# A change to a kernel

A Trainium2 kernel in raw Bass. Each change is traced through the code before it is run; then its result is given, and at the end why.

## The inputs

The reference program's inputs, by name, type and shape:

~~~text
x: float32 [64, 64, 256]
cond_1024: float32 [64, 256]
mask_Bx1x1xS_ff0: float32 [64, 1, 1, 64]
L0_cond_c_attn_w: float32 [256, 768]
L0_cond_c_attn_b: float32 [768]
L0_cond_c_proj_w: float32 [256, 256]
L0_cond_c_proj_b: float32 [256]
L0_cond_uk_w: float32 [256, 256]
L0_cond_uk_b: float32 [256]
L0_cond_uv_w: float32 [256, 256]
L0_cond_uv_b: float32 [256]
L0_attn_Wq: float32 [256, 256]
L0_attn_bq: float32 [256]
L0_attn_Wk: float32 [256, 256]
L0_attn_bk: float32 [256]
L0_attn_Wv: float32 [256, 256]
L0_attn_bv: float32 [256]
L0_attn_gamma: float32 [256]
L0_attn_beta: float32 [256]
L0_cond2_Wx: float32 [256, 1024]
L0_cond2_Wh: float32 [256, 1024]
L0_cond2_b: float32 [1024]
L0_ffn_w_gate: float32 [704, 256]
L0_ffn_w_up: float32 [704, 256]
L0_ffn_w_down: float32 [256, 704]
~~~

## The kernel

This version passes the check below. Parts that the changes do not touch are left out, as marked.

~~~python
from contextlib import ExitStack
import concourse.bass as bass
from concourse import mybir
from concourse.alu_op_type import AluOpType as ALU
F32 = mybir.dt.float32
F16 = mybir.dt.float16
BF16 = mybir.dt.bfloat16
ACT = mybir.ActivationFunctionType
AX = mybir.AxisListType
B = 64
S = 64
D = 256
# ... lines 13 to 15 left out
BLK = 16
P = 128
C = D // P
NT = B * S // P
# ... lines 20 to 27 left out
BIAS_C = sum(n for _, n, _ in BIASES)
W_A = 32.0
W_P = 32.0
W_L = 16.0
# ... lines 32 to 45 left out
class Tile:
    def __init__(self, loop, b):
        self.loop, self.b, self.parity = loop, b, b % 2
    def number(self):
        return self.b if self.loop is None else self.loop * 2 + self.b
    def pair(self):
        return self.b // 2 if self.loop is None else self.loop + self.b // 2
    def count(self, nth=1, per=1, back=0):
        c = per * (self.b - back) + nth
        return c if self.loop is None else self.loop * (2 * per) + c
    def pair_count(self, back=0):
        c = 16 * (self.b // 2 - back + 1)
        return c if self.loop is None else self.loop * 16 + c
def after(eng, sem, value):
    if isinstance(value, int) and value <= 0:
        return
    eng.wait_ge(sem, value)
def pipeline(eng, depth, step, first=4):
    last = NT - 2
    def at(n):
        step([Tile(None, n - k) if 0 <= n - k < NT else None for k in range(depth)])
    for n in range(first):
        at(n)
    with eng.Fori(0, (last - first) // 2) as loop:
        for odd in range(2):
            step([Tile(loop, first + odd - k) for k in range(depth)])
    for n in range(last, NT + depth - 1):
        at(n)
def blocks(t, n, p=P):
    return t[0:p, 0:n].rearrange("p (b k) -> p b k", k=BLK)
def spread(t, n, p=P):
    return t[0:p, 0:n // BLK, None].to_broadcast([p, n // BLK, BLK])
class Fp4:
    STEPS = 6
    SCALED = 4
    def __init__(self, sb, name, n, room=None, small=None):
        self.n = n
        self.amax, self.inverse = small or (sb(f"{name}_amax", [P, n // BLK]), sb(f"{name}_inverse", [P, n // BLK]))
        self.scale = sb(f"{name}_scale", [P, n // BLK])
        self.value, self.magnet = room or (sb(f"{name}_value", [P, n]), sb(f"{name}_magnet", [P, n], BF16))
    def magnitude(self, act, n):
        return act.activation(self.magnet[:, 0:n], self.value[:, 0:n], ACT.Abs, scale=MAGIC)
    def round(self, dve, src, n, work, count, magnet_ready, ready_count, steps=range(1, STEPS + 1)):
        v, mag = self.value[:, 0:n], self.magnet[:, 0:n]
        nb = n // BLK
        src = src.rearrange("p (b k) -> p b k", k=BLK)
        run = {
            1: lambda: dve.tensor_reduce(self.amax[:, 0:nb], src, AX.X, ALU.max, apply_absolute_value=True),
            2: lambda: dve.tensor_scalar(self.scale[:, 0:nb], self.amax[:, 0:nb], 1.0 / 6.0, 1e-12, ALU.mult, ALU.max),
            3: lambda: dve.reciprocal(self.inverse[:, 0:nb], self.scale[:, 0:nb]),
            4: lambda: dve.scalar_tensor_tensor(out=blocks(self.value, n), in0=src, scalar=NUDGE,
                                                in1=spread(self.inverse, n), op0=ALU.mult, op1=ALU.mult),
            5: lambda: dve.scalar_tensor_tensor(out=v, in0=mag, scalar=1.25 * MAGIC, in1=v, op0=ALU.max, op1=ALU.subtract),
            6: lambda: dve.scalar_tensor_tensor(out=v, in0=mag, scalar=1.25 * MAGIC, in1=v, op0=ALU.max, op1=ALU.subtract),
# ... lines 100 to 109 left out
def program(nc, ctx, inp, out):
# ... lines 111 to 114 left out
    def sem(name):
        return ctx.enter_context(nc.semaphore(name))
    pair01 = ctx.enter_context(nc.psum_tensor("bank01", [P, 2 * 512], F32))
    bank2 = ctx.enter_context(nc.psum_tensor("bank2", [P, 512], F32))
    bank = [pair01[:, 0:512], pair01[:, 512:1024], bank2[:, :]]
    wide = ctx.enter_context(nc.psum_tensor("bank345", [P, 3 * 512], F32))
    bank += [wide[:, 512 * i:512 * i + 512] for i in range(3)]
    pair67 = ctx.enter_context(nc.psum_tensor("bank67", [P, 2 * 512], F32))
    bank += [pair67[:, 0:512], pair67[:, 512:1024]]
    o_ps = [bank[4 + e][:, 0:2 * (HD + 1) * (H // 2)].rearrange("p (h m n) -> p h m n", m=2, n=HD + 1) for e in range(2)]
    o_wide = wide[:, 512:1536].rearrange("p (e n) -> p e n", e=2)
    o_part = lambda m, n: o_wide[:, :, 0:2 * (HD + 1) * (H // 2)].rearrange("p e (h m n) -> p e h m n", m=2, n=HD + 1)[:, :, :, m, 0:n]
    o_total = o_wide[:, :, 0:2 * (HD + 1) * (H // 2)].rearrange("p e (h m n) -> p e h m n", m=2, n=HD + 1)[:, :, :, 0, HD]
    by_bank = lambda t: t.rearrange("p (e h) d -> p e h d", e=2)
    x_cols_pairs = x_columns.rearrange("(c p) (n r) -> n p c r", p=P, r=2 * P)
    x_pairs = x.rearrange("b s d -> (b s) d").rearrange("(n j p) d -> n p j d", j=2, p=P)
    mask_sides = mask.rearrange("(n e) u v s -> e n (u v s)", e=2)
    x1_dram = nc.dram_tensor("x1_rows", (B * S, D), F32, kind="Internal").ap()
    x1_tiles = x1_dram.rearrange("(n p) d -> n p d", p=P)
    x1_steps = x1_dram.rearrange("(b s) d -> s b d", s=S)
    out_steps = out.rearrange("b s d -> s b d")
    bias_dram = nc.dram_tensor("bias_rows", (3, 3 * D + 3 * D + G4), BF16, kind="Internal").ap()
    vimg_dram = nc.dram_tensor("image_values", (B, H * (HD + 1)), F32, kind="Internal").ap()
    vimg_sides = vimg_dram.rearrange("(n e) c -> e n c", e=2)
    ident = sb("ident", [P, P])
    ident16 = sb("ident16", [P, P], F16)
    head_mask = sb("head_mask", [P, P])
    head_col = sb("head_col", [P, P // HD])
    causal = sb("causal", [P, KEYS])
    ones_bf = sb("ones_bf", [96, P], BF16)
    neg_half = sb("neg_half", [P, 1])
# ... lines 146 to 172 left out
    x_in = sb("x_in", [P, C, 2 * P])
# ... lines 174 to 179 left out
    add_mask = sb("add_mask", [P, NT, KEYS])
# ... lines 181 to 187 left out
    onT16 = sb("onT16", [P, 2, D], F16)
# ... lines 189 to 191 left out
    k2 = sb("k2", [P, D])
    v2 = sb("v2", [P, C, P + 2])
# ... lines 194 to 206 left out
    x_res = sb("x_res", [P, 2, D])
# ... lines 208 to 216 left out
    lstm_bias_rows = x_in.rearrange("p c r -> p (c r)")
# ... lines 218 to 220 left out
    fp4_x = Fp4(sb, "x", D, small=(bank[2][:, 0:D // BLK], bank[2][:, D // BLK:2 * D // BLK]))
    fp4_h = Fp4(sb, "h", FF, (prob[:, :, :].rearrange("p h k -> p (h k)")[:, 0:FF],
                              qk16[:, :, :, :].rearrange("p h s d -> p (h s d)").bitcast(BF16)[:, 0:FF]), small=(wide[:, 2 * FF:2 * FF + FF // BLK], wide[:, 2 * FF + FF // BLK:2 * FF + 2 * FF // BLK]))
    xq = sb("xq", [P, D])
    xq_split = sb("xq_split", [P, 2, D], F16)
# ... lines 226 to 239 left out
    fp4_w = {k: Fp4(sb, f"w_{k}", FFC * D, (ffn_room[:, FFC * D * i:FFC * D * (i + 1)],
                                            hqT16[:, 0].rearrange("p a k n -> p (a k n)").bitcast(BF16)))
             for i, k in enumerate(FP4_JOBS)}
    names = """ident_zero v16_zero consts_pool consts_dve w_ps w_hi w_done bias_work bias_stored split_hi scaled_w ffn_ps ffn_hi ffn_done
        cond_ps img_ps img_work kimg_ps vimg_ready vimg_stored setup_done quant_w
        xT_hi xT_lo qk_ps qkv_ps qk_hi qk_again qk_split v_hi v_lo kimg_in
        mask_ready scores_ps masked max_ready shifted probs p_hi p_lo img_part pv_ps sp_passed pe_passed dve_passed
        o_copied o_seeded o_sums o_added o_norm onT_ps onT_hi onT_lo y_ps y_sb yT_ps yT_hi yT_lo q2_ps q2_sb kv2_ps k2_sb v2_sb
        kv_ps kv_masked ctx_ps den_ready den_inv ctx_div resid stats_ready mean_ready var_ready
        rstd_ready neg_ready offset_ready z_ready zg_ready xb_ready x1_ready x1_hi x1_lo x1T_in
        bias_in gates_ps sig_if sig_o tanh_g i_g cell_ready tanh_c h_ready h_hi h_lo
        hT_ps magnet_w magnet_x magnet_h up_sb quant_x xq_ready xq_hi xq_lo b_passed b_zero gate_ps up_ps gate_sig_ready gate_done hid_ready
        quant_h h_parts hq_hi hq_lo down_ps out_ready""".split()
    s = {name: sem(name) for name in names}
    x_loaded = sem("x_loaded")
    mask_loaded = sem("mask_loaded")
    vimg_loaded = sem("vimg_loaded")
    xres_loaded = sem("xres_loaded")
    hqT_in = [sem(f"hqT_in{i}") for i in range(2)]
    xqT_in = sem("xqT_in")
    x1_stored = [sem(f"x1_stored{i}") for i in range(2)]
    qkT_in = sem("qkT_in")
    pT_in = [sem(f"pT_in{e}") for e in range(2)]
    x1_loaded = [sem(f"x1_loaded{i}") for i in range(2)]
    out_stored = [sem(f"out_stored{i}") for i in range(2)]
    w_loaded = {k: sem(f"w_loaded_{k}") for k in ("img_b",) +
                ("attn", "proj", "wx", "wh", "wq", "wk", "wv", "uk", "uv", "gate", "up", "down", "small", "cond", "bias_cols", "lstm_rows",
                 "bias")}
    block = ctx.enter_context(nc.Block())
    rows = lambda w: w.rearrange("(c p) n -> p c n", p=P)
    JOBS = ["attn", "uk", "uv", "proj", "wq", "wk", "wv"]
    prob_room = prob[:, :, :].rearrange("p h k -> p (h k)")
# ... lines 272 to 275 left out
    for k in FP4_JOBS:
        raw_of[k] = fp4_w[k].value
    def raw(k, c, n):
        return raw_of[k][:, 0:c * n].rearrange("p (c n) -> p c n", c=c)
    def units(k):
# ... lines 281 to 284 left out
        if k in ("wq", "wk", "wv", "uk", "uv"):
# ... lines 286 to 291 left out
            else:
                at = D * ("wq", "wk", "wv").index(k)
                found.append((tr, ps, lin16[:, 0, :, at:at + D], lin16[:, 1, :, at:at + D], W_L))
# ... lines 295 to 328 left out
    def unit_source(eng, k, u, i_ps):
        if i_ps is None:
# ... lines 331 to 334 left out
    def ffn_units(t4, place):
        return FFN_AT.get((t4.b, place), []) if t4 and t4.loop is None else []
    FFN_AT = {(NT - 2, "outer"): range(0, 2), (NT - 2, "heads"): range(2, 4), (NT - 1, "outer"): range(4, 6),
              (NT - 1, "ctx"): range(6, 8), (NT - 1, "mean"): range(8, 10), (NT - 1, "end"): range(10, 12)}
    SCALE_AT = {1: "down", 3: "gate", 5: "up"}
    parts3 = ((0, 0), (0, 1), (1, 0))
    def mask_count(t):
        c = 32 * (t.b // 2 + 1)
        return c if t.loop is None else t.loop * 32 + c
    def hold(eng, sem, value, passed):
        if isinstance(value, int) and value <= 0:
            return
        eng.wait_ge(sem, value)
# ... lines 348 to 350 left out
    def out_count(t):
        c = 32 * (t.b // 2)
        return c if t.loop is None else t.loop * 32 + c
    def x_of(t):
        return x_in[:, :, P * t.parity:P * t.parity + P]
    def x_part(t, part):
        return xT16[:, t.parity, part, :].rearrange("p (c r) -> p c r", c=C)
    def lo_part(dve, dst, src, factor, high):
        return dve.scalar_tensor_tensor(out=dst, in0=src, scalar=factor, in1=high, op0=ALU.mult, op1=ALU.subtract)
    @block.sync
    def _(sp):
# ... lines 362 to 370 left out
        for (name, n, _), b in zip(BIASES, (attn_b, proj_b, bk, bv, lstm_b)):
# ... lines 372 to 383 left out
        sp.dma_start(x_in[:, :, :], x_cols_pairs[0]).then_inc(x_loaded, 16)
# ... lines 385 to 401 left out
                sp.dma_start(raw(k, FFC, D)[:, 0:FFC - 1, :],
                             w[0:P * (FFC - 1), :].rearrange("(c p) n -> p c n", p=P)).then_inc(w_loaded[k], 16)
                sp.dma_start(raw(k, FFC, D)[0:FFR, FFC - 1, :], w[P * (FFC - 1):FF, :]).then_inc(w_loaded[k], 16)
        def probs_turn(t, e):
            hold(sp, s["p_lo"], t.count(e + 1, 2), "sp_passed")
            hold(sp, s["pv_ps"], t.count(e + 1, 2, back=1), "sp_passed")
            r = slice(8 * e, 8 * e + 8)
            sp.dma_start_transpose(pT[:, r, :], p16[:, r].rearrange("p h i k -> p (h i k)")).then_inc(pT_in[e], 16)
        def image_values(t):
            hold(sp, s["img_part"], t.count(2, 2, back=2), "sp_passed")
            for b in range(2):
# ... lines 413 to 427 stand in the diff
                hold(sp, s["scores_ps"], t1.count(2, 2, back=1), "sp_passed")
                for b in range(2):
                    r = slice(64 * b, 64 * b + 64)
                    sp.dma_start_transpose(qkT[:, b, :, 0:S], qk16[r].rearrange("p h s d -> p (h s d)")).then_inc(qkT_in, 16)
                if t1.loop is None and t1.b == 0:
                    sp.wait_ge(s["vimg_ready"], 1)
                    sp.dma_start(vimg_dram, vimg_rows[:, :, :].rearrange("b h c -> b (h c)")).then_inc(s["vimg_stored"], 16)
# ... lines 435 to 448 stand in the diff
            sp.dma_start(lstm_bias_rows[B * h:B * h + B, :].rearrange("p (j u) -> p j u", j=4),
                         lstm_b.rearrange("(j h u) -> h j u", j=4, h=2)[h].partition_broadcast(B)).then_inc(w_loaded["lstm_rows"], 16)
        for q in range(2):
            sp.wait_ge(x1_stored[q], 16 * NT // 2)
        def step(tiles):
            _, t2, _, t4, t5 = tiles
            if t4:
                q = t4.parity
                after(sp, s["out_ready"], t4.count(back=2))
                if t4.loop is None and t4.b == 0:
                    sp.wait_ge(s["ffn_done"], len(ffn_plan))
                    sp.wait_ge(s["b_zero"], 1)
                for e in range(2):
                    sp.dma_start(x1_res[64 * e:64 * e + 64, q, :], x1_steps[t4.number() * 2 + e]).then_inc(x1_loaded[q], 16)
            if t2:
                hold(sp, s["xq_lo"], t2.count(), "b_passed")
                hold(sp, s["up_ps"], t2.count(back=1), "b_passed")
                for c in range(C):
                    sp.dma_start_transpose(xqT16[:, c, :, :].rearrange("p a (e b) -> p (a e) b", e=2),
                                           xq_split[64 * c:64 * c + 64, :, :].rearrange("p a n -> p (a n)")).then_inc(xqT_in, 16)
# ... lines 469 to 473 left out
            if t5:
                q = t5.parity
                sp.wait_ge(s["out_ready"], t5.count())
                for e in range(2):
                    sp.dma_start(out_steps[t5.number() * 2 + e], out_rows[64 * e:64 * e + 64, q, :]).then_inc(out_stored[q], 16)
        pipeline(sp, 5, step, first=6)
        for q in range(2):
            sp.wait_ge(out_stored[q], 16 * NT)
    @block.gpsimd
    def _(pool):
# ... lines 484 to 508 left out
        def shift(t, e):
            r = slice(8 * e, 8 * e + 8)
            pool.wait_ge(s["max_ready"], t.count(e + 1, 2))
            pool.tensor_tensor(prob[:, r, :], prob[:, r, :], row_max[:, r, None].to_broadcast([P, 8, KEYS]),
                               ALU.subtract).then_inc(s["shifted"], 1)
        def probs_lo(t, e):
            r = slice(8 * e, 8 * e + 8)
            pool.wait_ge(s["p_hi"], t.count(e + 1, 2))
            pool.tensor_tensor(p16[:, r, 1, :], prob[:, r, 0:S], p16[:, r, 0, :], ALU.subtract).then_inc(s["p_lo"], 1)
        def image_part(t, e):
            pool.wait_ge(s["probs"], t.count(e + 1, 2))
            if e == 0:
                pool.wait_ge(vimg_loaded, t.count(per=32, nth=32))
                after(pool, s["o_seeded"], t.count(back=2))
            weight = prob[:, 8 * e:8 * e + 8, S:KEYS].rearrange("p (s r) k -> p s r k", s=2)
            pool.tensor_tensor(halves(o_img[:, t.parity], e), halves(vimg_in[:, t.parity], e), weight.to_broadcast([P, 2, 4, HD + 1]),
                               ALU.mult).then_inc(s["img_part"], 1)
        def step(tiles):
            t1, t2, _, t4, t5 = tiles
            if t2:
                shift(t2, 0)
            if t1:
                after(pool, s["scores_ps"], t1.count(2, 2, back=1))
                pool.tensor_copy(qkT[:, :, H // 2:H, S:KEYS].rearrange("p b g o -> p g (b o)"),
                                 kimgT[:, :, bass.ds(t1.number() * 2, 2)]).then_inc(s["kimg_in"], 1)
            if t5:
                pool.wait_ge(s["mean_ready"], t5.count())
                after(pool, s["rstd_ready"], t5.count(back=1))
                after(pool, s["z_ready"], t5.count(back=1))
                pool.tensor_tensor(var_eps[:, :], mean_var[:, 1:2], eps_ln[:, :], ALU.add).then_inc(s["var_ready"], 1)
                pool.wait_ge(s["var_ready"], t5.count())
                pool.tensor_tensor(rstd[:, :], var_eps[:, :], neg_half[:, :], ALU.pow).then_inc(s["rstd_ready"], 1)
# ... lines 541 to 553 stand in the diff
                after(pool, x1_stored[t5.parity], t5.pair_count(back=1))
# ... lines 555 to 561 stand in the diff
                    k = SCALE_AT[t4.b]
                    f, n = FP4_JOBS.index(k), N_FP4[k]
                    pool.wait_ge(s["quant_w"], Fp4.STEPS * (f + 1))
                    pool.tensor_tensor(blocks(fp4_w[k].value, n), blocks(fp4_w[k].value, n), spread(fp4_w[k].scale, n),
                                       ALU.mult).then_inc(s["scaled_w"], 1)
                pool.wait_ge(s["ctx_div"], t4.count())
                pool.wait_ge(s["y_sb"], t4.count())
                after(pool, s["z_ready"], t4.count(back=1))
                pool.tensor_tensor(res_rows[:, :], ctx_rows[:, :], y_rows[:, t4.parity, :], ALU.add).then_inc(s["resid"], 1)
# ... lines 571 to 581 stand in the diff
                after(pool, s["hq_lo"], t4.count(back=1))
# ... lines 583 to 591 stand in the diff
                pool.wait_ge(s["h_parts"], t4.count(2, 2))
                after(pool, hqT_in[1], t4.count(per=16, nth=16, back=1))
                if t1:
                    pool.wait_ge(s["h_ready"], t1.count(2, 2))
                pool.tensor_tensor(blocks(hq_split[:, 1], FF), blocks(fp4_h.value, FF), spread(h_fine, FF),
                                   ALU.mult).then_inc(s["hq_lo"], 1)
        pipeline(pool, 4, step)
    @block.tensor
    def _(pe):
        pe.wait_ge(s["consts_pool"], 1)
        pe.wait_ge(w_loaded["cond"], 16)
        for c in range(C):
            last = pe.transpose(bank[6][:, B * c:B * c + B], cond_sb[:, P * c:P * c + P], ident[0:B, 0:B])
        last.then_inc(s["cond_ps"], 1)
        ps_units = [p for p in plan if p[3] is not None]
# ... lines 607 to 634 left out
        def bias(dst, name, lo, hi):
            pe.matmul(dst, ones_bf[:, :], bias_bf[name][:, lo:hi], start=True, stop=False, skip_group_check=True)
        def qk(t):
            pe.wait_ge(s["xT_lo"], t.count())
            if t.loop is None and t.b == 0:
# ... lines 640 to 645 left out
            product(bank[2], lambda a, c: xT16[:, t.parity, a, P * c:P * c + P], lambda b, c: attn16[:, b, c, 0:2 * D], False)\
                .then_inc(s["qk_ps"], 1)
        def v_twice(t, h):
# ... lines 649 to 652 left out
            for c in range(C):
                for a, b in parts3:
                    for copy in range(2):
                        last = pe.matmul(bank[3][64 * copy:64 * copy + 64, D * h:D * h + D],
                                         xT16[:, t.parity, a, P * c + 64 * h:P * c + 64 * h + 64], attn16[:, b, c, 2 * D:3 * D],
# ... lines 658 to 660 left out
        def scores(t, e):
            if e == 0:
                hold(pe, qkT_in, t.count(per=32, nth=32), "pe_passed")
# ... lines 664 to 672 left out
        def attend(t, e):
            pe.wait_ge(pT_in[e], t.count(per=16, nth=16))
# ... lines 675 to 677 left out
            for side in range(2):
                for r in range(4):
                    for b in range(2):
                        q = slice(64 * b, 64 * b + 64)
                        last = pe.matmul(o_ps[e][q, 2 * r + side, :, :], pT[:, 8 * e + 4 * side + r, q],
                                         v16[:, t.parity, b, :, 8 * e + 2 * r + side, 0:HD + 1], start=True, stop=True,
# ... lines 684 to 690 left out
        def project(t):
            pe.wait_ge(s["onT_lo"], t.count())
            bias(bank[6][:, 0:D], "proj", 0, D)
            product(bank[6][:, 0:D], lambda a, c: onT16[:, a, P * c:P * c + P], lambda b, c: proj16[:, b, c, :],
                    False).then_inc(s["y_ps"], 1)
# ... lines 696 to 702 left out
        def linear_kv(t):
            bias(bank[6], "kv2", 0, 2 * D)
            product(bank[6], lambda a, c: yT16[:, a, P * c:P * c + P], lambda b, c: lin16[:, b, c, D:3 * D],
                    False).then_inc(s["kv2_ps"], 1)
        def outer(t):
            for q in ("k2_sb", "v2_sb", "q2_sb"):
                pe.wait_ge(s[q], t.count())
            for m in range(C):
                for b in range(2):
                    r = slice(64 * b, 64 * b + 64)
                    last = pe.matmul(bank[7 - b][:, (P + 2) * m:(P + 2) * (m + 1)], k2[r, P * m:P * m + P], v2[r, m, :],
                                     start=True, stop=True, skip_group_check=True)
            last.then_inc(s["kv_ps"], 1)
# ... lines 716 to 724 left out
        def ffn_transpose(t4, place):
            for i in ffn_units(t4, place):
                if i == 0:
                    pe.wait_ge(s["scaled_w"], len(FP4_JOBS))
                    pe.wait_ge(s["o_norm"], NT)
# ... lines 730 to 745 left out
        def lstm_products(t, e, chunks=range(C)):
            at = t.number() * 2 + e
# ... lines 748 to 762 left out
        def step(tiles):
            t1, t2, t3, t4, t5 = tiles
# ... lines 765 to 779 left out
            if t3:
                if t2:
                    pe.wait_ge(s["masked"], t2.count(2, 2))
                rows_transpose(t3, bank[0], o_rows[:, :, :].rearrange("p h d -> p (h d)"), "o_norm", "onT_ps")
# ... lines 784 to 795 left out
            if t3:
                rows_transpose(t3, bank[6][:, D:2 * D], y_rows[:, t3.parity, :], "y_sb", "yT_ps")
# ... lines 798 to 807 left out
        def gate_up(t, part):
            if part == 0:
                pe.wait_ge(xqT_in, t.count(per=32, nth=32))
                after(pe, s["hid_ready"], t.count(back=1))
            if part == 2:
                after(pe, s["quant_h"], t.count(Fp4.SCALED, Fp4.STEPS, back=1))
# ... lines 814 to 818 left out
        def h_transpose(t, e):
            pe.wait_ge(s["h_ready"], t.count(e + 1, 2))
            pe.transpose(bank[6][:, P * e:P * e + P], h_rows[:, t.parity, e, :], ident[:, :]).then_inc(s["hT_ps"], 1)
        def down(t):
            dst = bank[7][:, 0:D]
            after(pe, s["out_ready"], t.count(back=1))
            for part, pairs in ((0, ((0, 0), (0, 1))), (1, ((1, 0),))):
                pe.wait_ge(hqT_in[part], t.count(per=16, nth=16))
                for k in range(FFC):
                    for a, m in pairs:
                        last = pe.matmul(dst, hqT16[:, t.parity, a, k, :], dn16[:, m, k, :], start=k == 0 and (a, m) == (0, 0),
                                         stop=k == FFC - 1 and a == 1, skip_group_check=True)
            last.then_inc(s["down_ps"], 1)
        pe.wait_ge(s["x1T_in"], 16 * NT)
        pe.wait_ge(s["ffn_done"], len(ffn_plan))
        lstm_products(Tile(None, 0), 0).then_inc(s["gates_ps"], 1)
        def step(tiles):
            t1, _, t3, _, t5 = tiles
# ... lines 837 to 851 left out
            if t1 and t1.b < NT - 1:
# ... lines 853 to 856 left out
            if t1 and t1.b < NT - 1:
                lstm_products(Tile(None, t1.b + 1), 0, [1])
        for n in range(NT + 4):
            step([Tile(None, n - k) if 0 <= n - k < NT else None for k in range(5)])
    @block.scalar
    def _(act):
        for k, u, i, i_ps in plan:
            src = unit_source(act, k, u, i_ps)
            if u[3] is None:
                continue
            act.activation(u[2], src, ACT.Copy, scale=u[4]).then_inc(s["w_hi"], 1)
        def split_hi(k, dst):
            loaded(act, k)
            act.activation(dst[:, 0], raw(k, C, G4), ACT.Copy).then_inc(s["split_hi"], 1)
        def magnet(k):
            act.wait_ge(s["quant_w"], FP4_JOBS.index(k) * Fp4.STEPS + Fp4.SCALED)
# ... lines 873 to 875 left out
        def chore(t, place):
            if t and t.loop is None and (t.b, place) in chores:
                chores[t.b, place]()
        def x_hi(t):
            act.wait_ge(x_loaded, t.pair_count())
            after(act, s["qkv_ps"], t.count(back=2))
            act.copy(x_part(t, 0), x_of(t)).then_inc(s["xT_hi"], 1)
        def hi(t, dst, src, ready, done, free=None):
            act.wait_ge(s[ready], t.count())
            if free:
                after(act, s[free], t.count(back=1))
            act.copy(dst, src).then_inc(s[done], 1)
        def exp(t, e):
            act.wait_ge(s["shifted"], t.count(e + 1, 2))
            r = slice(8 * e, 8 * e + 8)
            act.activation(prob[:, r, :], prob[:, r, :], ACT.Exp, scale=1.0 / SCORE).then_inc(s["probs"], 1)
        def probs_hi(t, e):
            r = slice(8 * e, 8 * e + 8)
            act.wait_ge(s["probs"], t.count(e + 1, 2))
            after(act, pT_in[e], t.count(per=16, nth=16, back=1))
            act.copy(p16[:, r, 0, :], prob[:, r, 0:S]).then_inc(s["p_hi"], 1)
        def ffn_hi(t4, *places):
            for i in [i for place in places for i in ffn_units(t4, place)]:
                act.wait_ge(s["ffn_ps"], i + 1)
                _, ps, dst, _, factor = ffn_plan[i]
                act.activation(dst, ps(bank[FFN_BANKS[i % len(FFN_BANKS)]]), ACT.Copy, scale=factor).then_inc(s["ffn_hi"], 1)
        def step(tiles):
            t1, t2, t3, t4, t5 = tiles
            if t1 and (t1.loop is not None or t1.b < NT - 1):
                x_hi(Tile(t1.loop, t1.b + 1))
            if t1:
                act.wait_ge(s["qk_ps"], t1.count())
                after(act, qkT_in, t1.count(per=32, nth=32, back=1))
# ... lines 909 to 912 left out
            chore(t1, 0)
            if t4:
                act.wait_ge(s["q2_ps"], t4.count())
                after(act, s["ctx_ps"], t4.count(back=1))
                for m in range(C):
                    last = act.activation(q2T[:, m, :], bank[7][:, D + P * m:D + P * m + P], ACT.Relu,
                                          bias=bq_sb[:, m:m + 1], scale=1.0 / W_L)
                last.then_inc(s["q2_sb"], 1)
            if t2:
                exp(t2, 0)
            if t3:
# ... lines 924 to 954 stand in the diff
                act.copy(v16[:, t1.parity, :, 0, :, 0:HD], bank[3].rearrange("p (b h d) -> p b h d", b=2, d=HD))\
                    .then_inc(s["v_hi"], 1)
            ffn_hi(t4, "heads", "ctx")
            chore(t1, 1)
            if t3:
                act.wait_ge(s["y_ps"], t3.count())
# ... lines 961 to 966 stand in the diff
                after(act, s["x1T_in"], t5.count(per=16, nth=16, back=1))
                act.copy(x1_split[:, 0, :], x1_rows[:, t5.parity, :]).then_inc(s["x1_hi"], 1)
            ffn_hi(t4, "mean")
            if t5:
                if not t4:
                    ffn_hi(t5, "end")
        x_hi(Tile(None, 0))
        pipeline(act, 5, step, first=10)
        act.activation(warm[:, :], eps_ln[:, :], ACT.Sigmoid)
        def lstm_gates(t, e):
            g = bank[e]
            act.wait_ge(s["gates_ps"], t.count(e + 1, 2))
            after(act, s["h_ready"], t.count(e, 2))
            act.activation(sig[:, 0:4 * B], g[:, 0:4 * B], ACT.Sigmoid).then_inc(s["sig_if"], 1)
            act.activation(tan_g[:, :], g[:, 6 * B:8 * B], ACT.Tanh).then_inc(s["tanh_g"], 1)
            act.activation(sig[:, 4 * B:6 * B], g[:, 4 * B:6 * B], ACT.Sigmoid).then_inc(s["sig_o"], 1)
        def lstm_tanh(t, e):
            act.wait_ge(s["cell_ready"], t.count(e + 1, 2))
            act.activation(tan_c[e], cell[:, :], ACT.Tanh).then_inc(s["tanh_c"], 1)
        def lstm_hi(t, e):
            act.wait_ge(s["hT_ps"], t.count(e + 1, 2))
            act.copy(h16[:, 0, :, :].rearrange("p c b -> p (c b)"), bank[6][:, P * e:P * e + P]).then_inc(s["h_hi"], 1)
        def lstm_bias(t, e):
            if t.loop is None and t.b == NT - 1:
                return
            if t.loop is None and t.b == 0 and e == 0:
                act.wait_ge(w_loaded["lstm_rows"], 16 * 2)
            act.wait_ge(s["h_ready"], t.count(e + 1, 2))
# ... lines 995 to 1005 stand in the diff
                fp4_x.magnitude(act, D).then_inc(s["magnet_x"], 1)
            if t1:
                lstm_hi(t1, 0)
            if t3:
                act.wait_ge(s["gate_ps"], t3.count())
                after(act, s["gate_done"], t3.count(back=1))
                act.activation(gate_sig[:, :], wide[:, 0:FF], ACT.Sigmoid, scale=1.0 / W_G).then_inc(s["gate_sig_ready"], 1)
            if t2:
                act.wait_ge(s["xq_ready"], t2.count())
                after(act, xqT_in, t2.count(per=32, nth=32, back=1))
                act.copy(xq_split[:, 0, :], xq[:, :]).then_inc(s["xq_hi"], 1)
            if t1:
                lstm_bias(t1, 0)
            if t1:
                lstm_gates(t1, 1)
# ... lines 1021 to 1025 left out
    def _(dve):
# ... lines 1027 to 1032 left out
        dve.memset(v2[:, :, P:P + 2], 1.0)
# ... lines 1034 to 1047 left out
        def image_rows():
# ... lines 1049 to 1054 left out
            dve.tensor_scalar(kimg16[:, :, 0, :], rows_of(0), W_A, None, ALU.mult)
            dve.tensor_scalar(kimg16[:, :, 2, :], rows_of(0), W_A, None, ALU.mult).then_inc(work, 1)
            dve.tensor_scalar(vimg_rows[:, :, 0:HD], rows_of(1), W_A, None, ALU.mult).then_inc(work, 1)
            dve.wait_ge(work, 4)
            dve.scalar_tensor_tensor(out=kimg16[:, :, 1, :], in0=rows_of(0), scalar=W_A, in1=kimg16[:, :, 0, :],
                                     op0=ALU.mult, op1=ALU.subtract).then_inc(work, 1)
# ... lines 1061 to 1063 left out
            dve.tensor_tensor(h16[:, 1, :, :], condT[:, :, :], h16[:, 0, :, :], ALU.subtract).then_inc(s["h_lo"], 1)
# ... lines 1065 to 1067 left out
        for (name, n, _), factor in zip(BIASES, (W_A, W_P, W_L, W_L, 1.0)):
            last = dve.tensor_scalar(bias_cols[:, at:at + n], bias_cols[:, at:at + n], factor, None, ALU.mult)
            at += n
        last.then_inc(work, 1)
        for i in range(3):
# ... lines 1073 to 1075 left out
            dve.tensor_tensor(bias_cols[:, :], bias_cols[:, :], bias_part[:, i, :], ALU.subtract).then_inc(work, 1)
# ... lines 1077 to 1079 left out
        for k, u, i, i_ps in plan:
            src = unit_source(dve, k, u, i_ps)
            if u[3] is None:
# ... lines 1083 to 1100 left out
        def weight_round(k, steps):
# ... lines 1102 to 1104 left out
            fp4_w[k].round(dve, raw_of[k][:, 0:n], n, s["quant_w"], lambda j: f * Fp4.STEPS + j, s["magnet_w"], f + 1, steps)
        def split_lo(k, dst, n):
            dve.wait_ge(s["split_hi"], n)
            dve.tensor_tensor(dst[:, 1], raw(k, C, G4), dst[:, 0], ALU.subtract)
# ... lines 1109 to 1117 left out
        def chore(t, half):
            if t and t.loop is None:
                for do in chores.get((t.b, half), []):
                    do()
        def lo(t, dst, src, high, ready, done):
            dve.wait_ge(s[ready], t.count())
            dve.tensor_tensor(dst, src, high, ALU.subtract).then_inc(s[done], 1)
        def x_lo(t):
            after(dve, s["qkv_ps"], t.count(back=2))
            lo(t, x_part(t, 1), x_of(t), x_part(t, 0), "xT_hi", "xT_lo")
        def masked(t, e):
            if e == 0 and t.loop is None and t.b == 0:
# ... lines 1130 to 1133 left out
            for side in range(2):
                at = 8 * e + 4 * side
                last = dve.tensor_tensor(prob[:, at:at + 4, :],
                                         bank[side][:, 0:4 * KEYS].rearrange("p (r k) -> p r k", k=KEYS),
                                         add_mask[:, bass.ds(t.number(), 1), :].to_broadcast([P, 4, KEYS]), ALU.add)
# ... lines 1139 to 1144 left out
        def passed(sem, value):
            hold(dve, sem, value, "dve_passed")
        def ffn_lo(t4, place):
            for i in ffn_units(t4, place):
                dve.wait_ge(s["ffn_hi"], i + 1)
                _, ps, high, dst, factor = ffn_plan[i]
                lo_part(dve, dst, ps(bank[FFN_BANKS[i % len(FFN_BANKS)]]), factor, high).then_inc(s["ffn_done"], 1)
        def step(tiles):
            t1, t2, t3, t4, t5, t6 = tiles
            ctx_ps = bank[7][:, 0:C * (P + P // HD)].rearrange("p (m n) -> p m n", m=C)
            if t1 and (t1.loop is not None or t1.b < NT - 1):
                x_lo(Tile(t1.loop, t1.b + 1))
# ... lines 1157 to 1159 left out
            if t1:
                dve.wait_ge(s["qk_hi"], t1.count())
                heads = bank[2].rearrange("p (h d) -> p h d", d=HD)
                dve.tensor_tensor(qk16[:, 0:H, 2, :], heads[:, 0:H, :], qk16[:, 0:H, 0, :], ALU.subtract)
                dve.tensor_tensor(qk16[:, H:, 1, :], heads[:, H:, :], qk16[:, H:, 0, :], ALU.subtract)\
# ... lines 1165 to 1174 left out
            if t6:
                dve.wait_ge(s["x1_hi"], t6.count())
                dve.tensor_tensor(x1_split[:, 1, :], x1_rows[:, t6.parity, :], x1_split[:, 0, :], ALU.subtract)\
                    .then_inc(s["x1_lo"], 1)
            if t3:
                dve.wait_ge(s["o_copied"], t3.count())
                dve.wait_ge(s["img_part"], t3.count(2, 2))
                dve.tensor_tensor(o_part(0, HD + 1), o_part(0, HD + 1), by_bank(o_img[:, t3.parity]), ALU.add)\
# ... lines 1183 to 1188 left out
                after(dve, s["onT_ps"], t3.count(back=1))
                dve.tensor_tensor(by_bank(o_rows[:, :, :]), o_part(0, HD),
                                  by_bank(o_rec[:, :, None].to_broadcast([P, H, HD])), ALU.mult).then_inc(s["o_norm"], 1)
            if t4:
                dve.wait_ge(s["kv_ps"], t4.count())
                for b in range(2):
                    ps = bank[7 - b][:, 0:C * (P + 2)].rearrange("p (m n) -> p m n", m=C)
                    dve.tensor_tensor(kv_bd[:, b, :, 0:P], ps[:, :, 0:P], head_mask[:, None, :].to_broadcast([P, C, P]), ALU.mult)
                    last = dve.tensor_tensor(kv_bd[:, b, :, P:], ps[:, :, P:P + 1].to_broadcast([P, C, P // HD]),
                                             head_col[:, None, :].to_broadcast([P, C, P // HD]), ALU.mult)
                last.then_inc(s["kv_masked"], 1)
            if t3:
                lo(t3, onT16[:, 1, :], bank[0][:, 0:D], onT16[:, 0, :], "onT_hi", "onT_lo")
            ffn_lo(t4, "outer")
            if t4:
# ... lines 1204 to 1210 left out
                for m in range(C):
                    r = den_rec[:, 8 * m:8 * m + 8, None].to_broadcast([P, 8, HD])
                    last = dve.tensor_tensor(ctx_rows[:, P * m:P * m + P].rearrange("p (h d) -> p h d", d=HD),
                                             ctx_ps[:, m, 0:P].rearrange("p (h d) -> p h d", d=HD), r, ALU.mult)
# ... lines 1215 to 1217 left out
            if t1:
                dve.wait_ge(s["v_hi"], t1.count())
                dve.tensor_tensor(v16[:, t1.parity, :, 1, :, 0:HD], bank[3].rearrange("p (b h d) -> p b h d", b=2, d=HD),
                                  v16[:, t1.parity, :, 0, :, 0:HD], ALU.subtract).then_inc(s["v_lo"], 1)
            if t1:
                if t1.loop is None and t1.b == 0:
                    dve.wait_ge(mask_loaded, 16 * 2)
                    dve.scalar_tensor_tensor(out=add_mask[:, :, 0:S], in0=add_mask[:, :, 0:S], scalar=SCORE,
                                             in1=causal[:, None, 0:S].to_broadcast([P, NT, S]), op0=ALU.mult, op1=ALU.add)\
# ... lines 1227 to 1242 left out
        def lstm_cell(t, e):
            n = t.count(e + 1, 2)
            dve.wait_ge(s["sig_if"], n)
            dve.tensor_tensor(fc[:, :], sig[:, 2 * B:4 * B], cell[:, :], ALU.mult)
            dve.wait_ge(s["tanh_g"], n)
            dve.tensor_tensor(ig[:, :], sig[:, 0:2 * B], tan_g[:, :], ALU.mult).then_inc(s["i_g"], 1)
            dve.wait_ge(s["i_g"], n)
            dve.tensor_tensor(cell[:, :], fc[:, :], ig[:, :], ALU.add).then_inc(s["cell_ready"], 1)
        def lstm_h(t, e):
# ... lines 1252 to 1254 left out
            dve.tensor_tensor(h_rows[:, t.parity, e, :], sig[:, 4 * B:6 * B], tan_c[e], ALU.mult).then_inc(s["h_ready"], 1)
        def lstm_lo(t, e):
            dve.wait_ge(s["h_hi"], t.count(e + 2, 2))
            dve.tensor_tensor(h16[:, 1, :, :].rearrange("p c b -> p (c b)"), bank[6][:, P * e:P * e + P],
                              h16[:, 0, :, :].rearrange("p c b -> p (c b)"), ALU.subtract).then_inc(s["h_lo"], 1)
        K = Fp4.STEPS
        def quant_h(t, steps):
            fp4_h.round(dve, hid[:, :], FF, s["quant_h"], lambda k: t.count(k, K), s["magnet_h"], t.count(), steps)
        def quant_x(t, steps):
            fp4_x.round(dve, h_rows[:, t.parity, :, :].rearrange("p e u -> p (e u)"), D, s["quant_x"], lambda k: t.count(k, K), s["magnet_x"], t.count(), steps)
        def store_rows(t):
            q = t.parity
# ... lines 1267 to 1269 left out
            dve.scalar_tensor_tensor(out=out_rows[:, q, :], in0=bank[7][:, 0:D], scalar=1.0 / W_D,
                                     in1=x1_res[:, q, :], op0=ALU.mult, op1=ALU.add).then_inc(s["out_ready"], 1)
        def step(tiles):
            t1, t2, t3, t4, t5 = tiles
            if t2:
                dve.wait_ge(s["h_ready"], t2.count(2, 2))
                after(dve, s["xq_ready"], t2.count(back=1))
                quant_x(t2, range(1, 4))
            if t1:
                lstm_cell(t1, 0)
            if t2:
                quant_x(t2, [4])
            if t1:
                lstm_h(t1, 0)
            if t4:
                quant_h(t4, [5])
            if t2:
                quant_x(t2, [5, 6])
            if t1:
                lstm_lo(t1, 0)
            if t4:
                quant_h(t4, [6])
            if t3:
# ... lines 1293 to 1306 stand in the diff
            if t3:
                dve.wait_ge(s["hid_ready"], t3.count())
                quant_h(t3, [1])
            if t1:
                lstm_lo(t1, 1)
            if t5:
                store_rows(t5)
            if t3:
                after(dve, s["h_parts"], t3.count(2, 2, back=1))
                quant_h(t3, [2, 3])
                after(dve, s["hq_lo"], t3.count(back=1))
# ... lines 1318 to 1333 left out
~~~

## The check

Each version is built for the chip and then run in the instruction-level simulator with its race detector on. The run must end, and the outputs must be finite and agree with the reference within bounds. A version can fail by a data race, a semaphore race, a deadlock, NaN or inf, wrong values, a read of memory that it has not written, or a refusal by the build. The simulator fills memory that was never written with NaN and refuses most reads of bytes that still belong to an earlier tile.

## Change 1, to the kernel above

~~~diff
--- before.py
+++ after.py
@@ -413,15 +413,7 @@
                 sp.dma_start(vimg_in[64 * b:64 * b + 64, t.parity].rearrange("p h c -> p (h c)"),
                              vimg_sides[b][t.number()].partition_broadcast(S)).then_inc(vimg_loaded, 16)
         def step(tiles):
-            t1, t2, _, t4, _, t6 = tiles
-            if t1 and (t1.loop is not None or t1.b > 0):
-                image_values(t1)
-            if t4 and t4.parity == 0:
-                after(sp, s["xb_ready"], t4.count(back=1))
-                sp.dma_start(x_res[:, :, :], x_pairs[t4.pair()]).then_inc(xres_loaded, 16)
-            if t1 and t1.parity == 0 and (t1.loop is not None or t1.b < NT - 2):
-                sp.wait_ge(s["xT_lo"], t1.count(2))
-                sp.dma_start(x_in[:, :, :], x_cols_pairs[t1.pair() + 1]).then_inc(x_loaded, 16)
+            t1, t2, _, _, _, t6 = tiles
             if t1:
                 hold(sp, s["qk_again"], t1.count(), "sp_passed")
                 hold(sp, s["qk_split"], t1.count(), "sp_passed")
@@ -435,14 +427,18 @@
                     sp.wait_ge(s["vimg_stored"], 16)
                     image_values(t1)
                     late_loads()
+            if t2:
+                probs_turn(t2, 0)
             if t6:
                 hold(sp, s["x1_lo"], t6.count(), "sp_passed")
                 sp.dma_start_transpose(x1T_all[:, :, :, bass.ds(t6.number() * 2, 2), :].rearrange("p i c b s -> p (i c) (b s)"),
                                        x1_split[:, :, :].rearrange("p i d -> p (i d)")).then_inc(s["x1T_in"], 16)
+            if t2:
+                probs_turn(t2, 1)
+            if t6:
                 sp.dma_start(x1_tiles[t6.number()], x1_rows[:, t6.parity, :]).then_inc(x1_stored[t6.parity], 16)
-            if t2:
-                probs_turn(t2, 0)
-                probs_turn(t2, 1)
+            if t1 and (t1.loop is not None or t1.b > 0):
+                image_values(t1)
         pipeline(sp, 6, step, first=10)
         sp.wait_ge(s["xT_lo"], NT)
         for h in range(2):
@@ -541,13 +537,13 @@
             if t2:
                 image_part(t2, 0)
                 shift(t2, 1)
+            if t2:
+                probs_lo(t2, 0)
+                image_part(t2, 1)
+                probs_lo(t2, 1)
             if t5:
                 pool.wait_ge(s["z_ready"], t5.count())
                 pool.tensor_tensor(zg_rows[:, :], z_rows[:, :], gamma_sb[:, :], ALU.mult).then_inc(s["zg_ready"], 1)
-            if t2:
-                probs_lo(t2, 0)
-                image_part(t2, 1)
-                probs_lo(t2, 1)
             if t5:
                 pool.wait_ge(s["zg_ready"], t5.count())
                 pool.wait_ge(s["xb_ready"], t5.count())
@@ -555,7 +551,7 @@
                 after(pool, s["x1_lo"], t5.count(back=2))
                 pool.tensor_tensor(x1_rows[:, t5.parity, :], zg_rows[:, :], xb_rows[:, :], ALU.add).then_inc(s["x1_ready"], 1)
             if t4:
-                pool.wait_ge(xres_loaded, t4.pair_count())
+                pool.wait_ge(xres_loaded, t4.count(per=16, nth=16))
                 after(pool, s["x1_ready"], t4.count(back=1))
                 pool.tensor_tensor(xb_rows[:, :], x_res[:, t4.parity, :], beta_sb[:, :], ALU.add).then_inc(s["xb_ready"], 1)
                 if t4.loop is None and t4.b in SCALE_AT:
@@ -571,11 +567,6 @@
         pipeline(pool, 5, step, first=10)
         def step(tiles):
             t1, t2, _, t4 = tiles
-            if t2:
-                pool.wait_ge(s["quant_x"], t2.count(Fp4.STEPS, Fp4.STEPS))
-                after(pool, s["xq_lo"], t2.count(back=1))
-                pool.tensor_tensor(blocks(xq, D), blocks(fp4_x.value, D), spread(fp4_x.scale, D),
-                                   ALU.mult).then_inc(s["xq_ready"], 1)
             if t4:
                 pool.wait_ge(s["quant_h"], t4.count(2, Fp4.STEPS))
                 after(pool, s["hq_hi"], t4.count(back=1))
@@ -583,9 +574,13 @@
                 pool.tensor_tensor(h_coarse[:, :], fp4_h.scale[:, :], one_h[:, :], ALU.mult).then_inc(s["h_parts"], 1)
                 pool.wait_ge(s["h_parts"], t4.count(1, 2))
                 pool.tensor_tensor(h_fine[:, :], fp4_h.scale[:, :], h_coarse[:, :], ALU.subtract).then_inc(s["h_parts"], 1)
+            if t2:
+                pool.wait_ge(s["quant_x"], t2.count(Fp4.STEPS, Fp4.STEPS))
+                after(pool, s["xq_lo"], t2.count(back=1))
+                pool.tensor_tensor(blocks(xq, D), blocks(fp4_x.value, D), spread(fp4_x.scale, D),
+                                   ALU.mult).then_inc(s["xq_ready"], 1)
+            if t4:
                 pool.wait_ge(s["quant_h"], t4.count(Fp4.STEPS, Fp4.STEPS))
-                if t2:
-                    pool.wait_ge(s["xq_lo"], t2.count())
                 after(pool, hqT_in[0], t4.count(per=16, nth=16, back=1))
                 pool.tensor_tensor(blocks(hq_split[:, 0], FF), blocks(fp4_h.value, FF), spread(h_coarse, FF),
                                    ALU.mult).then_inc(s["hq_hi"], 1)
@@ -924,31 +919,31 @@
                 after(act, s["o_added"], t3.count(back=1))
                 act.wait_ge(s["pv_ps"], t3.count(2, 2))
                 act.copy(by_bank(o_sum[:, :, :]), o_part(1, HD)).then_inc(s["o_copied"], 1)
-            if t4:
-                act.wait_ge(s["kv2_ps"], t4.count())
-                after(act, s["kv_ps"], t4.count(back=1))
-                act.activation(k2[:, :], bank[6][:, 0:D], ACT.Relu, scale=1.0 / W_L).then_inc(s["k2_sb"], 1)
-                act.activation(v2[:, :, 0:P], bank[6][:, D:2 * D].rearrange("p (c n) -> p c n", c=C), ACT.Copy,
-                               scale=1.0 / W_L).then_inc(s["v2_sb"], 1)
+            if t2:
+                probs_hi(t2, 0)
             if t5:
                 act.wait_ge(s["mean_ready"], t5.count())
                 act.activation(neg_mean[:, :], mean_var[:, 0:1], ACT.Copy, scale=-1.0).then_inc(s["neg_ready"], 1)
                 act.wait_ge(s["neg_ready"], t5.count())
                 act.wait_ge(s["rstd_ready"], t5.count())
                 act.activation(offset[:, :], neg_mean[:, :], ACT.Copy, scale=rstd[:, 0:1]).then_inc(s["offset_ready"], 1)
+            if t4:
+                act.wait_ge(s["kv2_ps"], t4.count())
+                after(act, s["kv_ps"], t4.count(back=1))
+                act.activation(k2[:, :], bank[6][:, 0:D], ACT.Relu, scale=1.0 / W_L).then_inc(s["k2_sb"], 1)
+                act.activation(v2[:, :, 0:P], bank[6][:, D:2 * D].rearrange("p (c n) -> p c n", c=C), ACT.Copy,
+                               scale=1.0 / W_L).then_inc(s["v2_sb"], 1)
+            if t2:
+                exp(t2, 1)
+                probs_hi(t2, 1)
+            if t3:
+                hi(t3, onT16[:, 0, :], bank[0][:, 0:D], "onT_ps", "onT_hi", "y_ps")
+            if t5:
                 act.wait_ge(s["offset_ready"], t5.count())
                 after(act, s["zg_ready"], t5.count(back=1))
                 act.activation(z_rows[:, :], res_rows[:, :], ACT.Identity, bias=offset[:, 0:1], scale=rstd[:, 0:1])\
                     .then_inc(s["z_ready"], 1)
-            if t2:
-                probs_hi(t2, 0)
-            if t3:
-                hi(t3, onT16[:, 0, :], bank[0][:, 0:D], "onT_ps", "onT_hi", "y_ps")
-            if t2:
-                exp(t2, 1)
             ffn_hi(t4, "outer")
-            if t2:
-                probs_hi(t2, 1)
             if t1:
                 act.wait_ge(s["qkv_ps"], t1.count())
                 after(act, s["pv_ps"], t1.count(2, 2, back=2))
@@ -961,6 +956,16 @@
                 after(act, s["resid"], t3.count(back=2))
                 after(act, s["yT_ps"], t3.count(back=1))
                 act.activation(y_rows[:, t3.parity, :], bank[6][:, 0:D], ACT.Copy, scale=1.0 / W_P).then_inc(s["y_sb"], 1)
+            if t1 and t1.parity == 0 and (t1.loop is not None or t1.b < NT - 2):
+                act.wait_ge(s["xT_lo"], t1.count(2))
+                act.dma_start(x_in[:, :, :], x_cols_pairs[t1.pair() + 1]).then_inc(x_loaded, 16)
+            if t3 and t3.parity == 0:
+                after(act, s["xb_ready"], t3.count(back=2))
+                act.dma_start(x_res[:, t3.parity:t3.parity + 1, :], x_pairs[t3.pair()][:, 0:1]).then_inc(xres_loaded, 16)
+            if t3 and t3.parity == 1:
+                after(act, s["xb_ready"], t3.count(back=2))
+                act.dma_start(x_res[:, t3.parity:t3.parity + 1, :], x_pairs[t3.pair()][:, 1:2]).then_inc(xres_loaded, 16)
+            if t3:
                 hi(t3, yT16[:, 0, :], bank[6][:, D:2 * D], "yT_ps", "yT_hi", "kv2_ps")
             if t5:
                 act.wait_ge(s["x1_ready"], t5.count())
@@ -995,11 +1000,12 @@
             act.copy(bank[e], lstm_bias_rows).then_inc(s["bias_in"], 1)
         def step(tiles):
             t1, t2, t3, t4 = tiles
+            if t1:
+                lstm_gates(t1, 0)
             if t4:
                 act.wait_ge(s["quant_h"], t4.count(Fp4.SCALED, Fp4.STEPS))
                 fp4_h.magnitude(act, FF).then_inc(s["magnet_h"], 1)
             if t1:
-                lstm_gates(t1, 0)
                 lstm_tanh(t1, 0)
             if t2:
                 act.wait_ge(s["quant_x"], t2.count(Fp4.SCALED, Fp4.STEPS))
@@ -1293,14 +1299,13 @@
                 dve.wait_ge(s["gate_sig_ready"], t3.count())
                 dve.scalar_tensor_tensor(out=silu[:, :], in0=wide[:, 0:FF], scalar=1.0 / W_G, in1=gate_sig[:, :],
                                          op0=ALU.mult, op1=ALU.mult).then_inc(s["gate_done"], 1)
-            if t2:
-                dve.wait_ge(s["xq_hi"], t2.count())
-                dve.tensor_tensor(xq_split[:, 1, :], xq[:, :], xq_split[:, 0, :], ALU.subtract).then_inc(s["xq_lo"], 1)
-            if t3:
                 dve.wait_ge(s["up_ps"], t3.count())
                 dve.wait_ge(s["gate_done"], t3.count())
                 dve.scalar_tensor_tensor(out=hid[:, :], in0=wide[:, FF:2 * FF], scalar=1.0 / W_G, in1=silu[:, :],
                                          op0=ALU.mult, op1=ALU.mult).then_inc(s["hid_ready"], 1)
+            if t2:
+                dve.wait_ge(s["xq_hi"], t2.count())
+                dve.tensor_tensor(xq_split[:, 1, :], xq[:, :], xq_split[:, 0, :], ALU.subtract).then_inc(s["xq_lo"], 1)
             if t1:
                 lstm_cell(t1, 1)
                 lstm_h(t1, 1)
~~~

### Trace

1. Hunks in order.
 - SP `step`: drops the `x_res` and `x_in` loads, puts `probs_turn` on either side of the x1 transpose, and moves the x1 store and `image_values` to the end.
 - Pool: `probs_lo`/`image_part` of t2 move above `zg_rows`. `xres_loaded` is now waited per tile.
 - Pool, second pipeline: `xq` moves below `h_coarse`/`h_fine`, and a wait on `xq_lo` goes.
 - ACT: `probs_hi`, the t5 statistics, k2/v2, `exp(t2,1)`, onT and `z_rows` are reordered. It gains one `x_in` DMA and two half `x_res` DMAs.
 - ACT, LSTM: `lstm_gates(t1,0)` moves above the h magnitude.
 - DVE: `hid` moves above `xq_lo`.

2. x_in on ACT. The DMA waits `s["xT_lo"], t1.count(2)`. At t1.b=0 that is 2, so tiles 0 and 1 are split. DVE does `x_lo(b+1)` at the top of its step, after `xT_hi`, which ACT raised at its own step top. Both readers of the old pair are therefore finished. The following `x_hi(2)` waits `pair_count` = 32: 16 from SP's first load and 16 from this one. Middle trip, loop=0 with b=10: pair 5+1, and the next `x_hi` wait is 16·7=112. The last load is at tile 28, pair 15. Each pair is consumed before the next is issued, so the x_loaded increments cannot mix. This closes on `xT_lo`.

3. x_res shapes and indices. `x_pairs[n]` is [128,2,256]; `[:, 0:1]` is [128,1,256] and matches `x_res[:, q:q+1, :]`. In the loop t3 is Tile(loop,8) or (loop,9), pair loop+4. Parity is a Python number. Both operands are legal for a DMA from the ACT queue.

4. x_res overwrite. Could the load for tile n hit data still being read? It waits `xb_ready` at `t3.count(back=2)` = n-1, which means tile n-2, the last user of that half, has been added. Pool does that addition in the preceding step, so no cycle arises. For n=0 and n=1 the value is ≤0 and the wait is skipped. Whether `x_res` also serves as setup staging is in left-out lines.

5. x_res count. Pool waits `t4.count(per=16, nth=16)` = 16(n+1). Tile 0: 16; tile 1: 32; tile 10: 176. One increment of 16 per tile agrees.

6. Can load n+1 fill the count of load n? Load n+1 requires only xb_ready ≥ n, which proves load n-1 consumed, not load n. Nothing printed on ACT between the two waits for xb of tile n; `resid(n)` comes later in Pool's step. So loads n and n+1 may overlap on one semaphore. The Trainium skill's DMA page warns about exactly this: completion is not FIFO, and early engine increments can fill the count.

7. How heavily does that count here? The unchanged-semaphore case `vimg_loaded` in the passing version is a direct comparison. `image_values(1)` waits count 2·(1-2)+2=0, so it is issued with tile 0's loads possibly in flight on the same SP queue, and Pool waits 32 for tile 0. That shape survives the check. This does not prove hardware safety, but it shows that two successive increments from one queue are not reported. The two x_res loads also share one queue (ACT) and stand a whole step apart. The suspicion stays open as a risk.

8. `image_values` at the end of SP's step. It writes `vimg_in[parity]` after img_part for t1-2 and is read by `image_part` a step later. It now follows `probs_turn(t2,1)`, hence p_lo, hence Pool's vimg wait for t2. The ordering is stronger than before. The b=0 case keeps its own call.

9. SP order against ACT and Pool. `probs_turn(t2,0)` needs p_lo(t2,0). Pool reaches it after the t5 rstd, `image_part(t2,0)` and `shift(t2,1)`. ACT supplies `probs_hi(t2,0)` after `exp(t2,0)` and the o_sum copy. The x1 transpose then waits for x1_lo(t6), whose x1_hi came a step earlier. The store of `x1_rows` still follows the `x1_lo` wait, and Pool's reuse is held by `x1_stored`. All transposes stay on SP, so no second transposing stream appears.

10. Pool's moved block. `image_part(t2,1)` needs `exp(t2,1)`. Before that, ACT has `probs_hi(t2,0)`, neg/offset (rstd is earlier on Pool), and k2/v2. `probs_lo(t2,1)` needs `probs_hi(t2,1)`, also before ACT's z. `zg_rows` waits z_ready, issued afterwards by ACT, and z waits for `offset_ready` and for zg of the previous tile. No ring.

11. Could neg/offset ahead of k2 lock? ACT now waits mean_ready(t5) before k2_sb(t4). A ring needs DVE to form mean(t5) after `kv_masked(t4)` in the same step. Its lines are left out. `FFN_AT` orders "ctx" then "mean" for one t4, and resid(t4) follows ctx_div(t4). resid(t5) dates from the step before. No printed line makes a ring.

12. ACT hazards. `z_rows` keeps `offset_ready` and rstd, and Pool's rstd rewrite waits z_ready back=1. k2/v2 keep kv_ps back=1. onT keeps onT_ps and y_ps. `yT16` keeps yT_ps. p16's high part keeps pT_in back=1, and Pool's low part inherits that through p_hi.

13. LSTM ACT. `lstm_gates(t1,0)` waits gates_ps and the previous h_ready. DVE consumes magnet_h at `quant_h(t4,[5])`, after `lstm_h(t1,0)`, which needs only gates and tanh. ACT issues the magnitude before tanh; that needs quant_h step 4, whose line is left out, though the earlier version had the magnitude first too. No added edge forms a ring.

14. DVE `hid` before `xq_lo`. A lock needs up_ps(t3) to depend on xq_lo(t2). `gate_up` for t3 needs xqT_in of t3, from a prior step, and SP's xqT transpose for t2 itself waits up_ps(t3). `gate_done` is still waited before `silu` is read. No ring.

15. Pool `xq` later. It waits xq_lo back=1; h_coarse needs quant_h step 2. The dropped xq_lo(t2) wait guarded `hq_split`, a buffer `xq_lo` is not seen to touch; its allocation is left out. hq_hi keeps `hqT_in[0]` back=1 and hq_lo its own waits.

16. Weighing. The riskiest new access is the per-tile `x_res` load. Its memory order closes on `after(act, s["xb_ready"], t3.count(back=2))`. Its shared count (steps 6 and 7) is the main way to fail, as a semaphore race; a hidden ring through mean_ready comes second. The forecast is a pass, with moderate confidence.

Verdict before the run: it passes the check (chance of passing: 62 in 100).

### Result

The version failed with a semaphore race.

~~~text
SemaphoreRace: Activation (I-7262) increments semaphore 219:xres_loaded from 16 to 32 and is not ordered after Pool (I-871)'s wait for it >= 16, which can be met by Activation (I-7222) (incremented it to 16) and also by this update: on hardware the wait may pass after either.
~~~

## Trying a fix

Step 6 found this fault; step 7 discounted it. Activation's I-7222 and I-7262 are consecutive `x_res` loads on `xres_loaded`, raising 16 to 32. Pool's I-871 waits for 16. `t3.count(back=2)` leaves it unordered; waiting for the previous tile's `xb_ready` orders both parities without another semaphore.

~~~diff
--- before.py
+++ after.py
@@ -961,8 +961,8 @@
                 act.dma_start(x_in[:, :, :], x_cols_pairs[t1.pair() + 1]).then_inc(x_loaded, 16)
             if t3 and t3.parity == 0:
-                after(act, s["xb_ready"], t3.count(back=2))
+                after(act, s["xb_ready"], t3.count(back=1))
                 act.dma_start(x_res[:, t3.parity:t3.parity + 1, :], x_pairs[t3.pair()][:, 0:1]).then_inc(xres_loaded, 16)
             if t3 and t3.parity == 1:
-                after(act, s["xb_ready"], t3.count(back=2))
+                after(act, s["xb_ready"], t3.count(back=1))
                 act.dma_start(x_res[:, t3.parity:t3.parity + 1, :], x_pairs[t3.pair()][:, 1:2]).then_inc(xres_loaded, 16)
             if t3:
~~~

Load n+1 now follows `xb_ready` of tile n, hence Pool's wait for load n. The new edge lies within one step: Pool needs `p_hi(t2,1)` and `z_ready(t5)` first, and ACT issues both before the load. ACT also waits for `x1_ready(t5)` a few lines later, so a ring is unlikely. Counts and buffers stay unchanged. The remaining risk is a second fault among the reordered operations, hidden by the first. Chance of passing: 80 in 100.

The patched version passed the check.

The run confirms that the named race is gone and that the wider reordering passes with it; the patched version was not run on a chip. The patch cures the fault but adds more order than the buffer halves need. Load n+1 now waits for tile n's addition, so the two halves' loads can no longer be in flight together, an overlap that the change allowed. ACT still issues both half loads.

## Why change 1 failed

For a wait for at least a count, a later increment is safe if it is ordered after the wait, or after the increments that the wait counted. The message reports that the second increment is not ordered after Pool's wait; the loads met neither condition. Before the change one DMA filled both halves, and the next waited for `xb_ready` of the pair's second tile. A chip could be harmed (not run): the DMA page says two DMAs in flight on one semaphore can meet a wait early, leaving stale rows.

The trace in hindsight. Step 6 found the fault; step 7 then discounted it by analogy: "two successive increments from one queue are not reported". That assumed that in the passing version tile 1's `vimg_loaded` increments were not ordered after Pool's wait for tile 0. There `image_values(t1)` for tile 1 comes first in SP's step, and between it and tile 0's call stands only `late_loads()`, whose waits, if any, are in left-out lines. Why that shape passed cannot be read from the printed code, so the precedent was asserted, not traced. After the change step 8 itself orders `image_values(1)` behind `p_lo` of tile 0, hence behind Pool's `vimg_loaded` wait, so the changed version no longer has that shape. "Stand a whole step apart" is issue order, not completion. Step 16 named the semaphore race as the likeliest failure yet forecast a pass. Step 4's data order holds.

To carry over. When one paired load is split into per-tile loads on a single semaphore, each later load's increment is safe if its issue is ordered after the wait for the previous count, or after the increments which that wait counted; a guard that only frees the buffer half, two tiles back, does not by itself give that order.
